# A change to a kernel

A Trainium2 kernel in raw Bass. Each change is traced through the code before it is run; then its result is given, and at the end why.

## The inputs

From the reference program:

~~~python
kernel_name = 'mk_adaln_d1_jaxref_r8_395dfc'
_drawn_inputs = setup_inputs
def setup_inputs(seed: int=0):
    np.random.seed(seed)
    _w = jnp.asarray
    def _L0_attn_setup():
        import jax, jax.numpy as jnp
        import numpy as np
        HEADS = 16
        KV_HEADS = 4
        DIM_HEAD = 64
        SCALE = DIM_HEAD ** (-0.5)
        def _rotate_half(x):
            x1, x2 = jnp.split(x, 2, axis=-1)
            return jnp.concatenate((-x2, x1), axis=-1)
        def _rope_freqs(n, d):
            inv_freq = 1.0 / 10000.0 ** (jnp.arange(0, d, 2, dtype=jnp.float32) / d)
            freqs = jnp.einsum('i,j->ij', jnp.arange(n, dtype=jnp.float32), inv_freq)
            return jnp.concatenate((freqs, freqs), axis=-1)
        key = jax.random.key(seed)
        ks = jax.random.split(key, 4)
        b, n, dim = (2, 256, 128)
        inner = HEADS * DIM_HEAD
        s = dim ** (-0.5)
        return {'x': jax.random.normal(ks[0], (b, n, dim), jnp.float32), 'Wq': jax.random.normal(ks[1], (dim, inner), jnp.float32) * s, 'Wkv': jax.random.normal(ks[2], (dim, DIM_HEAD * KV_HEADS * 2), jnp.float32) * s, 'Wo': jax.random.normal(ks[3], (inner, dim), jnp.float32) * s, 'bo': jnp.zeros((dim,), jnp.float32)}
    _L0_attn_in = _L0_attn_setup()
    def _L0_ffn_setup():
        import jax, jax.numpy as jnp
        import numpy as np
        def _binarize(w):
            alpha = jax.lax.stop_gradient(jnp.mean(jnp.abs(w), axis=1, keepdims=True))
            bw = alpha * jnp.sign(w)
            return w + jax.lax.stop_gradient(bw - w)
        key = jax.random.key(seed)
        k1, k2, k3, k4, k5 = jax.random.split(key, 5)
        D, H = (128, 512)
        x = jax.random.normal(k1, (64, 196, D), dtype=jnp.float32)
        w1 = jax.random.normal(k2, (H, D), dtype=jnp.float32) * 0.02
        b1 = jax.random.normal(k3, (H,), dtype=jnp.float32) * 0.02
        w2 = jax.random.normal(k4, (D, H), dtype=jnp.float32) * 0.02
        b2 = jax.random.normal(k5, (D,), dtype=jnp.float32) * 0.02
        return {'x': x, 'w1': w1, 'b1': b1, 'w2': w2, 'b2': b2}
    _L0_ffn_in = _L0_ffn_setup()
    _L0_c = _w((lambda *s: np.random.randn(*s).astype(np.float32) * 0.05)(16, 128))
    _L0_wmod = _w((lambda *s: np.random.randn(*s).astype(np.float32) * 0.05)(128, 6 * 128) * 128 ** (-0.5))
    _d = {'L0_attn_x': _L0_attn_in['x'], 'L0_attn_Wq': _L0_attn_in['Wq'], 'L0_attn_Wkv': _L0_attn_in['Wkv'], 'L0_attn_Wo': _L0_attn_in['Wo'], 'L0_attn_bo': _L0_attn_in['bo'], 'L0_ffn_w1': _L0_ffn_in['w1'], 'L0_ffn_b1': _L0_ffn_in['b1'], 'L0_ffn_w2': _L0_ffn_in['w2'], 'L0_ffn_b2': _L0_ffn_in['b2'], 'L0_c': _L0_c, 'L0_wmod': _L0_wmod}
    _x0 = _d['L0_attn_x']
    _d['L0_attn_x'] = jax.random.normal(jax.random.fold_in(jax.random.key(seed), 1), (16, 256, 128), dtype=_x0.dtype)
    del _x0
    return _d
def setup_inputs(seed=0):
    import zlib
    import numpy as np
    out = dict(_drawn_inputs(seed))
    spreads = {'L0_attn_bo': (0.0, 0.325)}
    factors = {'L0_ffn_w1': 6.708, 'L0_ffn_b1': 8.0, 'L0_ffn_w2': 6.502, 'L0_ffn_b2': 8.0}
    for name, (base, spread) in spreads.items():
        noise = np.random.default_rng([zlib.crc32(name.encode()), seed]).standard_normal(out[name].shape)
        drawn = base * np.exp(spread * noise) if base else spread * noise
        out[name] = jnp.asarray(drawn.astype(out[name].dtype))
    for name, factor in factors.items():
        out[name] = (out[name] * factor).astype(out[name].dtype)
    return out
~~~

## The kernel

This version passes the check below. Parts that the changes do not touch are left out, as marked.

~~~python
from contextlib import ExitStack
import numpy as np
import concourse.bass as bass
from concourse import mybir
F32 = mybir.dt.float32
F32R = mybir.dt.float32r
ALU = mybir.AluOpType
ACT = mybir.ActivationFunctionType
AX = mybir.AxisListType
P = 128
B, N, D = 16, 256, 128
C = N // P
HEADS, KV, DH = 16, 4, 64
GROUP = HEADS // KV
INNER = HEADS * DH
PAIRS = HEADS // 2
QK = HEADS + KV
WIDE = (HEADS + 2 * KV) * DH
FF = 512
# ... lines 20 to 36 stand in the diff
QKV_ORDER = [(0, 2), (1, 2), (0, 0), (1, 0), (0, 1), (1, 1)]
def unit_banks():
    banks, turn = [], 0
# ... lines 40 to 46 stand in the diff
        banks.append(turn % 4)
        turn += 1
    return banks
UNIT_BANK = unit_banks()
TAIL_BANK = {u: (u[1] % 2 if u[0] == "bc" else int(u[0] == "zT")) for u in OUT_UNITS}
# ... lines 52 to 58 stand in the diff
        self.number = 2 * t + odd if isinstance(t, int) else None
    def __getattr__(self, name):
        return self.holds.get(name, False)
    def count(self, per, more, batch=0):
        return self.t * (2 * per) + (per * (self.odd + batch) + more)
    def batch(self, ahead):
        return self.t * 2 + (self.odd + ahead)
    def par(self, ahead):
        return (self.odd + ahead) % 2
def attention_steps(eng, body):
    body(Step(-1, 1, prep=True, norm=True))
    body(Step(0, 0, attn=True, prep=True, norm=True))
    with eng.Fori(0, B // 2 - 2) as t:
        body(Step(t, 1, attn=True, prep=True, out=True, norm=True))
        body(Step(t, 2, attn=True, prep=True, out=True, norm=True))
    body(Step(B // 2 - 2, 1, attn=True, prep=True, out=True, norm=True))
    body(Step(B // 2 - 2, 2, attn=True, prep=True, out=True, norm=True))
    body(Step(B // 2 - 1, 1, attn=True, out=True))
    body(Step(B // 2, 0, out=True, tail=True))
def mlp_steps(eng, body, first=False):
# ... lines 79 to 81 left out
    if first:
# ... lines 83 to 92 left out
        mlp_step(n // 2, n % 2)
def has(st, u):
    return st.out if u in OUT_UNITS else st.attn if u in LATE_UNITS else st.prep
def ahead(u):
# ... lines 97 to 111 stand in the diff
    return [u[1:] for _, u in units(st, s if end else s - 1) if u[0] == "qkv"]
def nth_unit(st, place):
    mine = sum(has(st, u) for _, u in ALL_UNITS[:place + 1])
    every, late, out = len(ALL_UNITS), len(LATE_UNITS), len(OUT_UNITS)
    first = every - out - late
    if st.number == -1:
        return mine
    if st.number == 0:
        return first + mine
    if st.tail:
        return first + (every - out) + (B - 2) * every + late + out + mine
    return st.count(every, first + (every - out) - every + mine)
def bank(st, place):
    return TAIL_BANK[ALL_UNITS[place][1]] if st.tail else UNIT_BANK[place]
def last_in_bank(st, place):
    for k in range(place - 1, -1, -1):
        if has(st, ALL_UNITS[k][1]) and bank(st, k) == bank(st, place):
            return ALL_UNITS[k][1], 0
    if st.number == -1:
        return None
    before = Step(0, 0, prep=not st.tail, attn=st.number != 0, out=st.number != 0)
    for k in range(len(ALL_UNITS) - 1, -1, -1):
        if UNIT_BANK[k] == bank(st, place) and has(before, ALL_UNITS[k][1]):
            assert st.tail or ALL_UNITS[k][1] not in OUT_UNITS
            return ALL_UNITS[k][1], 1
def adaln_layer(nc, x, wq, wkv, wo, bo, w1, b1, w2, b2, c, wmod, cos, sin, out):
    ctx = ExitStack()
    with ctx:
        def sb(name, shape, dt=F32):
            return ctx.enter_context(nc.sbuf_tensor(name, shape, dt))
        def sem(name):
            return ctx.enter_context(nc.semaphore(name))
        ident = sb("ident", [P, P])
        ident_r = sb("ident_r", [P, P], F32R)
        minus_half = sb("minus_half", [P, C])
        xa = sb("xa", [P, B, C, D])
        w_all = sb("w_all", [P, WIDE])
        w_hi = sb("w_hi", [P, WIDE], F32R)
        w_lo = sb("w_lo", [P, WIDE], F32R)
        wo_sb = sb("wo_sb", [P, PAIRS, D])
        cos_sb = sb("cos_sb", [P, C, DH])
        sin_sb = sb("sin_sb", [P, C, DH])
        w1_sb = sb("w1_sb", [P, KF, D])
        w2_sb = sb("w2_sb", [P, FF])
        alpha1 = sb("alpha1", [P, KF])
        alpha2 = sb("alpha2", [P, 1])
        b1_sb = sb("b1_sb", [P, KF])
        b2_sb = sb("b2_sb", [P, 1])
        bo_sb = sb("bo_sb", [P, 1])
# ... lines 161 to 167 stand in the diff
        ga_bo = sb("ga_bo", [P, B])
        gb_alpha = sb("gb_alpha", [P, B])
        gb_b2 = sb("gb_b2", [P, B])
        stats = sb("stats", [P, C, 6])
        pause = sb("pause", [P, 1])
        mean_var = sb("mean_var", [P, C, 2])
        var_eps = sb("var_eps", [P, C])
        rstd = sb("rstd", [P, C])
        xn = sb("xn", [P, C, D])
        h_t = sb("h_t", [P, N])
        h_hi = [sb(f"h_hi{i}", [P, N], F32R) for i in range(2)]
        h_lo = [sb(f"h_lo{i}", [P, N], F32R) for i in range(2)]
        rot_a = [sb(f"rot_a{i}", [P, 8, DH]) for i in range(2)]
        rot_b = [sb(f"rot_b{i}", [P, 8, DH]) for i in range(2)]
        rot_sum = [sb(f"rot_sum{i}", [P, 8, DH]) for i in range(2)]
        qk_rot = sb("qk_rot", [P, C, QK, 2, DH], F32R)
        v_hi = [sb(f"v_hi{i}", [P, C, KV, DH + 1], F32R) for i in range(2)]
        v_lo = [sb(f"v_lo{i}", [P, C, KV, DH + 1], F32R) for i in range(2)]
        k_hi2 = [sb(f"k_hi2{i}", [P, KV, N], F32R) for i in range(2)]
# ... lines 187 to 192 stand in the diff
        probs_lo = [sb(f"probs_lo{i}", [P, C, 2, N], F32R) for i in range(2)]
        o_un = sb("o_un", [DH + 1, PAIRS, 2, N])
        sums = sb("sums", [P, 16])
        recip = sb("recip", [P, 16])
        recip_hi = sb("recip_hi", [P, 16], F32R)
        recip_lo = sb("recip_lo", [P, 16], F32R)
        recip_parts = [sb(f"recip_parts{i}", [P, N], F32R) for i in range(2)]
        select = sb("select", [P, PAIRS, DH], F32R)
        o_t = sb("o_t", [P, PAIRS, N])
        z_sb = sb("z_sb", [P, N])
        s1t = sb("s1t", [P, KF, P], F32R)
        sign1 = probs[0][:, 0, :, :].rearrange("p h (k d) -> p (h k) d", k=2)
        sign2 = probs[0][:, 1, :, :].rearrange("p h i -> p (h i)")
        s2t = w_all[:, 0:FF].rearrange("p (k f) -> p k f", k=KF)
# ... lines 207 to 213 stand in the diff
        score_ps, o_ps, unit_ps = banks("score_ps", 2), banks("o_ps", 2), banks("unit_ps", 4)
        mlp_xt_ps, mlp_zt_ps, ff1_ps = score_ps[0], score_ps[1], [unit_ps[2:4], unit_ps[0:2]]
        x0_in, x_in, wq_in, wo_in, rope_in = sem("x0_in"), sem("x_in"), sem("wq_in"), sem("wo_in"), sem("rope_in")
        c_in, wmod_in, ffw_in, bias_in = sem("c_in"), sem("wmod_in"), sem("ffw_in"), sem("bias_in")
        consts_ready, ident_zero, ident_ready = sem("consts_ready"), sem("ident_zero"), sem("ident_ready")
        w_hi_ready, w_lo_ready = sem("w_hi_ready"), sem("w_lo_ready")
# ... lines 220 to 224 left out
        unit_full = sem("unit_full")
        ln_stats, ln_aggr, ln_var, ln_rstd, ln_out = (
            sem("ln_stats"), sem("ln_aggr"), sem("ln_var"), sem("ln_rstd"), sem("ln_out"))
# ... lines 228 to 233 left out
        neg_max_zero, max_ready, max_t_ready = sem("neg_max_zero"), sem("max_ready"), sem("max_t_ready")
# ... lines 235 to 240 left out
        z_ready, x2_ready = sem("z_ready"), sem("x2_ready")
# ... lines 242 to 246 left out
            sem("s2r_ready"), sem("g_hi_ready"), sem("pool_g_lo_ready"), sem("dve_g_lo_ready"))
        y_out = [sem(f"y_out{i}") for i in range(2)]
        block = ctx.enter_context(nc.Block())
        @block.sync
# ... lines 251 to 257 stand in the diff
            sp.dma_start(sin_sb[:, :, :], sin.rearrange("(c p) d -> p c d", p=P)).then_inc(rope_in, 16)
            sp.dma_start(bo_sb[:, :], bo.rearrange("(p o) -> p o", o=1)).then_inc(bias_in, 16)
            sp.dma_start(b2_sb[:, :], b2.rearrange("(p o) -> p o", o=1)).then_inc(bias_in, 16)
            for k in range(KF):
                sp.dma_start(b1_sb[:, k:k + 1], b1[k * P:(k + 1) * P].rearrange("(p o) -> p o", o=1)).then_inc(bias_in, 16)
            sp.dma_start(w1_sb[:, :, :], w1.rearrange("(k p) d -> p k d", p=P)).then_inc(ffw_in, 16)
            sp.dma_start(w2_sb[:, :], w2).then_inc(ffw_in, 16)
            for b in range(1, B, 5):
                sp.dma_start(xa[:, b:b + 5, :, :], x[b:b + 5].rearrange("b (c p) d -> p b c d", p=P)).then_inc(x_in, 16)
            sp.dma_start(wo_sb[:, :, :], wo.rearrange("(s p) n -> p s n", p=P)).then_inc(wo_in, 16)
            def high_parts(st, quarter, batch):
                sp.wait_ge(q_ready, st.count(8, 2 * quarter + 2, batch))
                sp.dma_start(q_him[quarter % 2][0:DH, :, :].bitcast(F32),
                             q_hilo[st.par(batch)][0:DH, 4 * quarter:4 * quarter + 4, :].bitcast(F32)).then_inc(q_him_in[quarter], 16)
            def maxima(st, quarter, batch):
                sp.wait_ge(max_t_ready, st.count(4, quarter + 1, batch))
                sp.dma_start(q_him[quarter % 2][DH:DH + 1, :, :].bitcast(F32).rearrange("o h (c i) -> o (h c) i", c=C),
                             neg_max_t[quarter % 2][:, :].bitcast(F32)).then_inc(q_him_in[quarter], 16)
            def gather_sums(st, half, batch):
                sp.wait_ge(o_un_ready, st.count(8, 4 * half + 4, batch))
                sp.dma_start(sums[:, :], o_un[DH:DH + 1, 4 * half:4 * half + 4, :, :]
                             .rearrange("o s h (b t) -> o (s h b) t", t=16)).then_inc(sums_in[half], 16)
            def spread_reciprocals(st, half, batch):
                sp.wait_ge(recip_lo_ready, st.count(2, half + 1, batch))
                for first, part in ((0, recip_hi), (32, recip_lo)):
                    sp.dma_start(recip_parts[half][first:first + PAIRS, :].bitcast(F32).rearrange("h (b t) -> h b t", t=16),
                                 part[:, :].bitcast(F32)).then_inc(recip_in[half], 16)
            def step(st):
                if st.attn:
# ... lines 287 to 304 left out
            with sp.Fori(0, B // 2) as t:
                for odd in range(2):
                    sp.wait_ge(y_ready, t * 2 + (odd + 1))
                    sp.dma_start(out[bass.ds(t * 2 + odd, 1)].rearrange("b (c p) d -> p (b c) d", p=P),
                                 y_sb[odd][:, :, :]).then_inc(y_out[odd], 16)
            for odd in range(2):
                sp.wait_ge(y_out[odd], 16 * (B // 2))
        @block.gpsimd
        def _(pool):
            pool.memset(ident[:, :], 0.0).then_inc(ident_zero, 1)
# ... lines 315 to 318 left out
            for i in range(2):
                pool.memset(v_hi[i][:, :, :, DH:DH + 1].bitcast(F32), 1.0)
                pool.memset(v_lo[i][:, :, :, DH:DH + 1].bitcast(F32), 0.0).then_inc(consts_ready, 1)
# ... lines 322 to 338 left out
            def step(st):
                for s in range(PAIRS):
                    if st.norm and s == STATISTICS_AT + 1:
                        rsqrt(st.count(1, 1, 2))
                    for place, w in slot_order(st, s):
                        if w == ("scores", 1):
                            for jc in range(2 if s in ON_POOL else 1):
                                pool.wait_ge(probs_ready, st.count(16, 2 * s + jc + 1))
# ... lines 347 to 362 left out
            def mlp_step(st):
                if st.norm and st.number != -2:
                    rsqrt(st.count(1, B + 1, 2))
                if st.ff2:
                    pool.wait_ge(g_hi_ready, st.count(1, 1, -1))
                    pool.tensor_tensor(g_lo[st.par(-1)][:, 0:3, :], g_sb[st.par(-1)][:, 0:3, :],
                                       g_hi[st.par(-1)][:, 0:3, :].bitcast(F32), ALU.subtract).then_inc(pool_g_lo_ready, 1)
# ... lines 370 to 372 left out
        def _(act):
# ... lines 374 to 376 left out
            act.activation(w_hi[:, :], w_all[:, :], ACT.Copy).then_inc(w_hi_ready, 1)
            act.wait_ge(c_t_ps, 1)
            act.activation(c_t[:, :], o_ps[0][:, 0:B], ACT.Copy).then_inc(c_t_ready, 1)
            act.wait_ge(mod_shifts, 1)
            act.wait_ge(ident_ready, 1)
            act.activation(ident_r[:, :], ident[:, :], ACT.Copy).then_inc(ident_r_ready, 1)
            def unit(st, place, u):
                kind, ps, par = u[0], unit_ps[bank(st, place)], st.par(ahead(u))
                if kind in ("s", "zT", "bc") or (kind == "qkv" and u[2] != 2) or u == ("yT", 0):
                    return
                act.wait_ge(unit_full, nth_unit(st, place))
                if kind == "xT":
                    b = st.batch(1)
                    act.activation(h_t[:, :], ps[:, 0:N], ACT.Identity, scale=mod[:, 1, bass.ds(b, 1)],
                                   bias=mod[:, 0, bass.ds(b, 1)]).then_inc(h_ready, 1)
                    act.wait_ge(h_ready, st.count(1, 1, 1))
                    act.activation(h_hi[0][:, :], h_t[:, :], ACT.Copy).then_inc(h_hi_ready, 1)
                if kind == "qkv":
                    act.activation(v_hi[par][:, u[1], :, 0:DH],
                                   ps[:, 256:512].rearrange("p (g d) -> p g d", g=KV), ACT.Copy).then_inc(v_hi_ready, 1)
                if kind == "kt":
                    high = ps[0:DH, :].rearrange("p (g i) -> p g i", g=2)
                    for half in range(2):
                        act.activation(k_hi2[par][half * DH:half * DH + DH, 2 * u[1]:2 * u[1] + 2, :], high,
                                       ACT.Copy).then_inc(k_hi_ready, 1)
                    act.activation(k_lo1[par][0:DH, 2 * u[1]:2 * u[1] + 2, :],
                                   ps[DH:P, :].rearrange("p (g i) -> p g i", g=2), ACT.Copy).then_inc(k_lo_ready, 1)
                if kind == "qt":
                    act.activation(q_hilo[par][:, 2 * u[1]:2 * u[1] + 2, :],
                                   ps[:, :].rearrange("p (h i) -> p h i", h=2), ACT.Copy).then_inc(q_ready, 1)
                if kind == "mT":
                    quarter = u[1]
                    if st.number != (-1, 0, None, None)[quarter]:
                        act.wait_ge(q_him_in[(quarter - 2) % 4], st.count(32, -32 if quarter < 2 else 0, ahead(u) + 1))
                    act.activation(neg_max_t[quarter % 2][:, :], ps[0:4 * C, 0:P], ACT.Copy).then_inc(max_t_ready, 1)
                if kind == "yT":
                    b = st.batch(-1)
                    act.activation(z_sb[:, :], ps[:, 0:N], ACT.Identity, scale=mod[:, 2, bass.ds(b, 1)],
                                   bias=ga_bo[:, bass.ds(b, 1)]).then_inc(z_ready, 1)
# ... lines 416 to 420 left out
            def signs():
                for half in range(2):
                    act.activation(select[32 * half:32 * half + 32, :, :],
                                   ident[0:32, 0:PAIRS].unsqueeze(2).broadcast_to([32, PAIRS, DH]), ACT.Copy).then_inc(select_ready, 1)
# ... lines 425 to 431 left out
            def mlp_step(st):
# ... lines 433 to 443 left out
                if st.store:
                    b, par = st.batch(-2), st.par(0)
# ... lines 446 to 453 left out
            def step(st):
                for s in range(PAIRS):
                    for place, w in slot_order(st, s):
                        if place is not None:
                            unit(st, place, w)
                        elif w[0] == "scores":
                            jc = w[1]
                            act.wait_ge(scores_full, st.count(16, 2 * s + jc + 1))
                            act.activation(probs[s % 2][:, jc, :, :].rearrange("p h i -> p (h i)"),
                                           score_ps[jc][:, :], ACT.Exp, scale=SCALE)
                            act.activation(probs_hi[s % 2][:, jc, :, :].rearrange("p h i -> p (h i)"),
                                           score_ps[jc][:, :], ACT.Exp, scale=SCALE).then_inc(probs_ready, 1)
# ... lines 466 to 481 left out
        def _(dve):
            def row(b, ch):
                return xa[:, bass.ds(b, 1), ch, :].rearrange("p b d -> p (b d)")
            def statistics(done, b):
                for ch in range(C):
                    ins = dve.bn_stats(stats[:, ch, :], row(b, ch))
                ins.then_inc(ln_stats, 1)
                dve.wait_ge(ln_stats, done)
                dve.memset(pause[:, :], 0.0)
                for ch in range(C):
                    ins = dve.bn_aggr(mean_var[:, ch, :], stats[:, ch, :])
                ins.then_inc(ln_aggr, 1)
                dve.wait_ge(ln_aggr, done)
                dve.tensor_scalar(var_eps[:, :], mean_var[:, :, 1], EPS, None, ALU.add).then_inc(ln_var, 1)
            def normalise_tokens(done, b):
                dve.wait_ge(ln_rstd, done)
                for ch in range(C):
                    ins = dve.tensor_scalar(xn[:, ch, :], row(b, ch), mean_var[:, ch, 0:1], rstd[:, ch:ch + 1],
                                            ALU.subtract, ALU.mult)
                ins.then_inc(ln_out, 1)
            dve.memset(select[64:P, :, :].bitcast(F32), 0.0).then_inc(select_ready, 1)
            for i in range(2):
                dve.memset(recip_parts[i][:, :].bitcast(F32), 0.0)
                dve.memset(k_lo1[i][DH:DH + 1, :, :].bitcast(F32), 1.0).then_inc(consts_ready, 1)
# ... lines 506 to 509 left out
            dve.wait_ge(silu_steps, 1)
            dve.reciprocal(c_silu[:, :], c_silu[:, :]).then_inc(silu_steps, 1)
            dve.wait_ge(silu_steps, 2)
            dve.tensor_tensor(c_silu[:, :], c_sb[:, :], c_silu[:, :], ALU.mult).then_inc(silu_ready, 1)
# ... lines 514 to 521 stand in the diff
            for k in (1, 4):
                ins = dve.tensor_scalar(mod[:, k, :], mod[:, k, :], 1.0, None, ALU.add)
            ins.then_inc(mod_shifts, 1)
            def unit(st, place, u):
                kind, ps, par = u[0], unit_ps[bank(st, place)], st.par(ahead(u))
                if kind in ("kt", "qt", "mT", "yT"):
                    return
                dve.wait_ge(unit_full, nth_unit(st, place))
                if kind == "xT":
                    dve.wait_ge(h_hi_ready, st.count(1, 1, 1))
                    dve.tensor_tensor(h_lo[0][:, :], h_t[:, :], h_hi[0][:, :].bitcast(F32), ALU.subtract).then_inc(h_lo_ready, 1)
                if kind == "qkv":
                    ch, n = u[1:]
                    k, heads = QKV_ORDER.index((ch, n)), 4 if n == 2 else 8
                    if n == 2:
                        dve.wait_ge(v_hi_ready, st.count(2, ch + 1, 1))
                        dve.tensor_tensor(v_lo[par][:, ch, :, 0:DH], ps[:, 256:512].rearrange("p (g d) -> p g d", g=KV),
                                          v_hi[par][:, ch, :, 0:DH].bitcast(F32), ALU.subtract)
                    if st.number != -1 or k >= 2:
                        dve.wait_ge(rot_summed, st.count(6, k - 1, 1))
                    raw = ps[:, 0:heads * DH].rearrange("p (h d) -> p h d", h=heads)
                    halves = ps[:, 0:heads * DH].rearrange("p (h t d) -> p h t d", h=heads, t=2)
                    dve.tensor_tensor(rot_a[k % 2][:, 0:heads, :], raw,
                                      cos_sb[:, ch:ch + 1, :].broadcast_to([P, heads, DH]), ALU.mult)
                    dve.tensor_tensor(rot_b[k % 2][:, 0:heads, :].rearrange("p h (t d) -> p h t d", t=2),
                                      halves[:, :, ::-1, :],
                                      sin_sb[:, ch:ch + 1, :].broadcast_to([P, heads, DH])
                                      .rearrange("p h (t d) -> p h t d", t=2), ALU.mult).then_inc(rot_parts, 1)
                if kind == "s":
# ... lines 551 to 557 stand in the diff
                        ins = dve.tensor_tensor(o_t[h * DH:h * DH + DH, u[1], :], o_un[0:DH, u[1], h, :],
                                                ps[h * DH:h * DH + DH, 0:N], ALU.mult)
                    ins.then_inc(o_t_ready, 1)
                if kind == "zT":
                    b = st.batch(-1)
                    dve.tensor_tensor(xa[:, bass.ds(b, 1), :, :].rearrange("p b c d -> p (b c) d"),
                                      ps[:, 0:N].rearrange("p (c d) -> p c d", c=C),
                                      xa[:, bass.ds(b, 1), :, :].rearrange("p b c d -> p (b c) d"),
                                      ALU.add).then_inc(x2_ready, 1)
# ... lines 567 to 574 left out
            def gates():
                dve.wait_ge(bias_in, 16 * (2 + KF))
                for n, k in enumerate((2, 5)):
# ... lines 578 to 588 left out
            def alphas():
                dve.wait_ge(ffw_in, 32)
                dve.tensor_reduce(alpha1[:, :], w1_sb[:, :, :], AX.X, ALU.add, apply_absolute_value=True)
                dve.tensor_reduce(alpha2[:, :], w2_sb[:, :], AX.X, ALU.add, apply_absolute_value=True).then_inc(alpha_raw, 1)
                dve.wait_ge(alpha_raw, 1)
                dve.tensor_scalar(alpha1[:, :], alpha1[:, :], 1.0 / D, None, ALU.mult)
                dve.tensor_scalar(gb_alpha[:, :], mod[:, 5, :], alpha2[:, 0:1], 1.0 / FF, ALU.mult, ALU.mult).then_inc(alpha_ready, 1)
            def mlp_step(st):
                if st.norm and st.number != -2:
                    statistics(st.count(1, B + 1, 2), st.batch(2))
                if st.ff2:
                    dve.wait_ge(gelu_done, st.count(KF, 0))
                    dve.tensor_copy(g_hi[st.par(-1)][:, :, :], g_sb[st.par(-1)][:, :, :]).then_inc(g_hi_ready, 1)
                if st.mod:
                    dve.wait_ge(mlp_h_ready, st.count(1, 1, 1))
                    dve.tensor_copy(h_hi[st.par(1)][:, :], h_t[:, :]).then_inc(mlp_h_hi_ready, 1)
# ... lines 605 to 610 left out
                if st.ff2:
                    dve.wait_ge(g_hi_ready, st.count(1, 1, -1))
                    dve.tensor_tensor(g_lo[st.par(-1)][:, 3, :], g_sb[st.par(-1)][:, 3, :],
                                      g_hi[st.par(-1)][:, 3, :].bitcast(F32), ALU.subtract).then_inc(dve_g_lo_ready, 1)
                if st.store:
                    b, par = st.batch(-2), st.par(0)
                    dve.wait_ge(mlp_zt_full, st.count(1, 1, -2))
                    if st.number not in (2, 3):
                        dve.wait_ge(y_out[par], st.t * 16 + -16)
# ... lines 620 to 622 left out
            def step(st):
                for s in range(PAIRS):
# ... lines 625 to 637 left out
                    if st.attn and s not in ON_POOL:
                        dve.wait_ge(probs_ready, st.count(16, 2 * s + 2))
                        dve.tensor_tensor(probs_lo[s % 2][:, 1, :, :], probs[s % 2][:, 1, :, :],
                                          probs_hi[s % 2][:, 1, :, :].bitcast(F32), ALU.subtract).then_inc(dve_lo_ready, 1)
# ... lines 642 to 650 left out
        def _(pe):
            pe.wait_ge(ident_ready, 1)
            pe.wait_ge(silu_ready, 1)
            pe.transpose(o_ps[0][:, 0:B], c_silu[:, :], ident[0:B, 0:B]).then_inc(c_t_ps, 1)
            pe.wait_ge(c_t_ready, 1)
            pe.wait_ge(wmod_in, 16)
            for k in range(6):
                ins = pe.matmul(o_ps[1][:, k * B:(k + 1) * B], wmod_sb[:, k * D:(k + 1) * D], c_t[:, :], start=True, stop=True)
            ins.then_inc(mod_ps, 1)
            def wait_for_reader(st, u, back):
                kind, of = u[0], ahead(u) - back
                if kind == "xT":
                    pe.wait_ge(h_ready, st.count(1, 1, of))
                if kind == "qkv":
                    pe.wait_ge(rot_parts, st.count(6, QKV_ORDER.index(u[1:]) + 1, of))
                if kind == "kt":
                    pe.wait_ge(k_lo_ready, st.count(2, u[1] + 1, of))
                if kind == "qt":
# ... lines 669 to 671 left out
                if kind == "mT":
                    pe.wait_ge(max_t_ready, st.count(4, u[1] + 1, of))
                if kind == "bc":
                    pe.wait_ge(o_t_ready, st.count(8, u[1] + 1, of))
                if kind == "yT":
# ... lines 677 to 691 stand in the diff
                        pe.wait_ge(h_lo_ready, st.count(1, 1, 1))
                        if st.number == -1:
                            pe.wait_ge(w_lo_ready, 1)
                    own, cols = slice(ch * P, (ch + 1) * P), slice(n * 512, (n + 1) * 512)
                    pe.matmul(ps[:, :], h_hi[0][:, own], w_hi[:, cols], start=True, stop=False)
                    pe.matmul(ps[:, :], h_hi[0][:, own], w_lo[:, cols], start=False, stop=False)
# ... lines 698 to 716 stand in the diff
                        pe.wait_ge(q_ready, st.count(8, h // 2 + 1, ahead(u)))
                    if h % 8 == 0:
                        pe.wait_ge(k_hi_ready, st.count(4, h // 4 + 2, ahead(u)))
                    for ch in range(C):
                        ins = pe.matmul(ps[:, ch * N:(ch + 1) * N], q_hilo[par][:, h, ch * P:(ch + 1) * P],
# ... lines 722 to 728 stand in the diff
                        pe.wait_ge(recip_in[half], st.count(32, 32, ahead(u)))
                    ins = pe.matmul(ps[:, 0:N], select[:, 2 * (u[1] % 4):2 * (u[1] % 4) + 2, :].rearrange("k h d -> k (h d)"),
                                    recip_parts[half][:, :], start=True, stop=True)
                if kind == "yT":
                    pe.wait_ge(o_t_ready, st.count(8, 0))
                    own = slice(u[1] * P, (u[1] + 1) * P)
                    for s in range(PAIRS):
# ... lines 736 to 745 stand in the diff
                    pe.wait_ge(k_lo_ready, st.count(2, s // 4 + 1))
                if s % 2 == 0 and jc == 0:
                    pe.wait_ge(q_him_in[s // 2], st.count(32, 32))
                if st.number != 0 or s > 0:
                    pe.wait_ge(probs_ready, st.count(16, k - 1))
                js, hs, ps = slice(jc * P, (jc + 1) * P), slice(2 * s, 2 * s + 2), score_ps[jc]
                pe.matmul(ps[:, :], k_hi2[par][:, g, js],
                          q_hilo[par][:, hs, :].rearrange("p h i -> p (h i)"), start=True, stop=False)
                pe.matmul(ps[:, :], k_lo1[par][:, g, js],
                          q_him[s // 2 % 2][:, s % 2 * 2:s % 2 * 2 + 2, :].rearrange("p h i -> p (h i)"),
                          start=False, stop=True).then_inc(scores_full, 1)
            def product_with_v(st, s, part):
                pair, par = (s - 1) % 8, st.par(0 if s >= 1 else -1)
                i, g = pair % 2, 2 * pair // GROUP
                if part == 0:
# ... lines 761 to 780 stand in the diff
                for k in range(KF):
                    pe.transpose(score_ps[0][:, k * P:(k + 1) * P], sign1[:, k, :], ident[:, :])
                for k in range(KF):
                    ins = pe.transpose(score_ps[1][:, k * P:(k + 1) * P], sign2[:, k * P:(k + 1) * P], ident[:, :])
                ins.then_inc(sign_ps, 1)
            def mlp_step(st):
                if st.number == -2:
                    pe.wait_ge(probs_ready, 2 * B * PAIRS)
                if st.number == 0:
# ... lines 790 to 794 left out
                if st.number == 1:
                    pe.wait_ge(x2_ready, B)
                    pe.wait_ge(o_un_ready, B * PAIRS)
                if st.ff1:
                    pe.wait_ge(mlp_h_lo_ready, st.count(1, 1))
                    if st.number not in (0, 1):
                        pe.wait_ge(gelu_done, st.count(KF, 0, -1))
                    for k in range(KF):
                        into = ff1_ps[st.par(0)][k // 2][:, (k % 2) * N:(k % 2) * N + N]
                        pe.matmul(into, s1t[:, k, :], h_hi[st.par(0)][:, :], start=True, stop=False)
                        ins = pe.matmul(into, s1t[:, k, :], h_lo[st.par(0)][:, :], start=False, stop=True)
                    ins.then_inc(ff1_done, 1)
                if st.store:
                    pe.wait_ge(mlp_z_ready, st.count(1, 1, -2))
                    if st.number != 2:
                        pe.wait_ge(y_ready, st.count(1, 0, -2))
                    for ch in range(C):
                        ins = pe.transpose(mlp_zt_ps[:, ch * P:(ch + 1) * P], z_sb[:, ch * P:(ch + 1) * P], ident[:, :])
                    ins.then_inc(mlp_zt_full, 1)
                if st.norm:
                    pe.wait_ge(ln_out, st.count(1, B + 1, 2))
                    if st.number != -2:
                        pe.wait_ge(mlp_h_ready, st.count(1, 0, 2))
                    for ch in range(C):
                        ins = pe.transpose(mlp_xt_ps[:, ch * P:(ch + 1) * P], xn[:, ch, :], ident[:, :])
                    ins.then_inc(mlp_xt_full, 1)
                if st.ff2:
                    if st.number == 1:
                        pe.wait_ge(s2r_ready, 1)
                    if st.number not in (1, 2):
                        pe.wait_ge(mlp_z_ready, st.count(1, 0, -2))
                    for part, g in enumerate((g_hi, g_lo)):
                        if part == 0:
# ... lines 828 to 831 left out
                        for k in range(KF):
                            ins = pe.matmul(o_ps[st.par(-1)][:, 0:N], s2r[:, k, :], g[st.par(-1)][:, k, :],
                                            start=(part, k) == (0, 0), stop=(part, k) == (1, KF - 1))
                    ins.then_inc(ff2_done, 1)
            def step(st):
                if st.number == 0:
                    pe.wait_ge(consts_ready, 5)
                    pe.wait_ge(select_ready, 3)
# ... lines 840 to 848 stand in the diff
                            product_with_v(st, s, w[1])
                    if st.number == -1 and s == SIGNS_AT:
                        signs()
                    if st.tail and s == 1:
                        mlp_steps(pe, mlp_step, first=True)
# ... lines 854 to 857 left out
def rotary_tables():
    inv_freq = (1.0 / 10000.0 ** (np.arange(0, DH, 2, dtype=np.float32) / np.float32(DH))).astype(np.float32)
    freqs = np.arange(N, dtype=np.float32)[:, None] * inv_freq[None, :]
    cos, sin = np.cos(freqs), np.sin(freqs)
    return (np.concatenate([cos, cos], 1).astype(np.float32), np.concatenate([-sin, sin], 1).astype(np.float32))
def kernel(**inputs):
# ... lines 864 to 870 left out
    out = nc.dram_tensor("out_x", (B, N, D), F32, kind="ExternalOutput").ap()
# ... lines 872 to 874 left out
~~~

## The check

Each version is built for the chip and then run in the instruction-level simulator with its race detector on. The run must end, and the outputs must be finite and agree with the reference within bounds. A version can fail by a data race, a semaphore race, a deadlock, NaN or inf, wrong values, a read of memory that it has not written, or a refusal by the build. The simulator fills memory that was never written with NaN and refuses most reads of bytes that still belong to an earlier tile.

## Change 1, to the kernel above

~~~diff
--- before.py
+++ after.py
@@ -20,17 +20,36 @@
 KF = FF // P
 SCALE = DH ** -0.5
 EPS = 1e-5
-UNITS = [
-    [("s", 4), ("s", 5), ("s", 6), ("s", 7), ("xT", 0), ("qt", 4), ("mT", 1)],
-    [("qkv", 0, 2), ("s", 8), ("qkv", 1, 2), ("qt", 5), ("s", 9)],
-    [("s", 10), ("s", 11), ("qkv", 0, 0), ("qt", 6), ("mT", 2)],
-    [("s", 12), ("qkv", 1, 0), ("bc", 4), ("bc", 5), ("kt", 0), ("qt", 7)],
-    [("bc", 6), ("bc", 7), ("s", 13), ("s", 14), ("s", 15), ("yT", 0), ("mT", 3)],
-    [("yT", 1), ("kt", 1), ("qkv", 0, 1), ("qt", 0), ("qt", 1)],
-    [("s", 0), ("s", 1), ("s", 2), ("s", 3), ("qkv", 1, 1), ("mT", 0), ("zT", 0)],
-    [("bc", 0), ("bc", 1), ("bc", 2), ("qt", 2), ("qt", 3), ("bc", 3)],
+SLOTS = [
+    "S0 s4 S1 s5 m s6 m s7 m xT0 m xT0 m qt4 m qt4 qt4 qt4 mT1",
+    "S0 qkv02 S1 m qt5 m qt5 m qt5 m qt5 m s8 m qkv12 s9",
+    "S0 s10 S1 s11 m qt6 m qt6 m qt6 m qt6 m qkv00 m mT2",
+    "S0 bc4 S1 bc5 m qt7 m qt7 m qt7 m qt7 m s12 m qkv10",
+    "S0 bc6 S1 bc7 m s13 m kt0 m kt0 m kt0 m kt0 m s14 s15 yT0 mT3",
+    "S0 qkv01 S1 m qt0 m qt0 m qt0 m qt0 m qt1 m yT1 qt1 qt1 qt1",
+    "S0 s0 S1 s1 m s2 m s3 m kt1 m kt1 m kt1 m kt1 qkv11 zT0 zT0 mT0",
+    "S0 bc0 S1 bc1 m qt2 m qt2 m qt2 m qt2 m qt3 m qt3 qt3 qt3 bc2 bc3",
 ]
-ALL_UNITS = [(slot, u) for slot, units in enumerate(UNITS) for u in units]
+def parsed(slots):
+    found = []
+    for text in slots:
+        words, slot, product = text.split(), [("un",)], 0
+        for n, word in enumerate(words):
+            kind = word.rstrip("0123456789")
+            number = word[len(kind):]
+            if kind == "S":
+                slot.append(("scores", int(number)))
+            elif kind == "m":
+                slot.append(("pv", product))
+                product += 1
+            else:
+                name = (kind, *map(int, number)) if kind == "qkv" else (kind, int(number))
+                slot.append(("part", name, words[:n].count(word), word not in words[n + 1:]))
+        found.append(slot)
+    return found
+ORDER = parsed(SLOTS)
+ALL_UNITS = [(slot, w[1]) for slot, order in enumerate(ORDER) for w in order if w[0] == "part" and w[3]]
+PLACE = {u: k for k, (_, u) in enumerate(ALL_UNITS)}
 LATE_UNITS = ([("qt", s) for s in range(4, PAIRS)] + [("s", h) for h in range(4, HEADS)] + [("mT", q) for q in range(1, 4)]
               + [("bc", s) for s in range(4)])
 OUT_UNITS = [("bc", s) for s in range(4, PAIRS)] + [("yT", 0), ("yT", 1), ("zT", 0)]
@@ -40,7 +59,7 @@
     for _, u in ALL_UNITS:
         if u == ("yT", 1):
             banks.append(first_half)
-            assert turn - first_turn < 4
+            assert turn - first_turn <= 4
             continue
         if u == ("yT", 0):
             first_half, first_turn = turn % 4, turn
@@ -52,7 +71,6 @@
 STATISTICS_AT, NORMALISE_AT, RECIPROCALS_AT = 4, 6, (5, 2)
 SIGNS_AT = 4
 ON_POOL = (1, 3, 4, 5, 7)
-WORK = [("un",), ("scores", 0), ("scores", 1), ("pv", 0), ("pv", 1), ("pv", 2), ("pv", 3)]
 class Step:
     def __init__(self, t, odd, **holds):
         self.t, self.odd, self.holds = t, odd, holds
@@ -97,15 +115,12 @@
     return -1 if u in OUT_UNITS else 0 if u in LATE_UNITS else 1
 def units(st, slot):
     return [(k, u) for k, (s, u) in enumerate(ALL_UNITS) if s == slot and has(st, u)]
+def slot_parts(st, s):
+    held = {"scores": st.attn, "pv": st.attn if s >= 1 else st.out, "un": st.attn if s >= 2 else st.out}
+    return [w for w in ORDER[s] if (has(st, w[1]) if w[0] == "part" else held[w[0]])]
 def slot_order(st, s):
-    held = {"scores": st.attn, "pv": st.attn if s >= 1 else st.out, "un": st.attn if s >= 2 else st.out}
-    rest, order = units(st, s), []
-    for w in WORK:
-        if held[w[0]]:
-            order.append((None, w))
-            if rest and w[0] in ("scores", "pv"):
-                order.append(rest.pop(0))
-    return order + rest
+    return [(PLACE[w[1]], w[1]) if w[0] == "part" else (None, w)
+            for w in slot_parts(st, s) if w[0] != "part" or w[3]]
 def rotated(st, s, end):
     if end == st.attn or (st.attn and s == 0):
         return []
@@ -161,7 +176,6 @@
         c_sb = sb("c_sb", [B, D])
         c_silu = sb("c_silu", [B, D])
         c_t = sb("c_t", [P, B])
-        wmod_sb = sb("wmod_sb", [P, 6 * D])
         mod = sb("mod", [P, 6, B])
         gate_sign = sb("gate_sign", [P, B])
         gate_abs = sb("gate_abs", [P, B])
@@ -187,6 +201,7 @@
         k_lo1 = [sb(f"k_lo1{i}", [DH + 1, KV, N], F32R) for i in range(2)]
         q_hilo = [sb(f"q_hilo{i}", [P, HEADS, N], F32R) for i in range(2)]
         q_him = [sb(f"q_him{i}", [DH + 1, 4, N], F32R) for i in range(2)]
+        neg_max = sb("neg_max", [P, 4, P], F32R)
         neg_max_t = [sb(f"neg_max_t{i}", [4 * C, P], F32R) for i in range(2)]
         probs = [sb(f"probs{i}", [P, C, 2, N]) for i in range(2)]
         probs_hi = [sb(f"probs_hi{i}", [P, C, 2, N], F32R) for i in range(2)]
@@ -207,7 +222,7 @@
         g_sb, g_hi, g_lo = ([part[i][:, :, :, :].rearrange("p c h i -> p (c h) i") for i in range(2)]
                             for part in (probs, probs_hi, probs_lo))
         s2r = q_hilo[0][:, 0:2, :].rearrange("p a (b d) -> p (a b) d", b=2)
-        neg_max = [w_all[:, 2 * FF + i * P:2 * FF + (i + 1) * P] for i in range(4)]
+        wmod_sb = probs[1][:, :, :, :].rearrange("p c h i -> p (c h i)")[:, 0:6 * D]
         y_sb = [w_all[:, FF + i * C * D:FF + (i + 1) * C * D].rearrange("p (c d) -> p c d", c=C) for i in range(2)]
         def banks(name, n):
             return [ctx.enter_context(nc.psum_tensor(f"{name}{i}", [P, 512], F32)) for i in range(n)]
@@ -251,7 +266,7 @@
         def _(sp):
             sp.dma_start(c_sb[:, :], c).then_inc(c_in, 16)
             sp.dma_start(xa[:, 0, :, :], x[0].rearrange("(c p) d -> p c d", p=P)).then_inc(x0_in, 16)
-            sp.dma_start(wmod_sb[:, :], wmod).then_inc(wmod_in, 16)
+            sp.dma_start(wmod_sb, wmod).then_inc(wmod_in, 16)
             sp.dma_start(w_all[:, 0:INNER], wq).then_inc(wq_in, 16)
             sp.dma_start(w_all[:, INNER:WIDE], wkv).then_inc(wq_in, 16)
             sp.dma_start(cos_sb[:, :, :], cos.rearrange("(c p) d -> p c d", p=P)).then_inc(rope_in, 16)
@@ -514,8 +529,7 @@
             normalise_tokens(1, 0)
             dve.wait_ge(w_hi_ready, 1)
             dve.tensor_tensor(w_lo[:, :], w_all[:, :], w_hi[:, :].bitcast(F32), ALU.subtract).then_inc(w_lo_ready, 1)
-            dve.wait_ge(w_lo_ready, 1)
-            dve.memset(w_all[:, 2 * FF:WIDE], 0.0).then_inc(neg_max_zero, 1)
+            dve.memset(neg_max[:, :, :].bitcast(F32), 0.0).then_inc(neg_max_zero, 1)
             dve.wait_ge(mod_ps, 1)
             dve.tensor_copy(mod[:, :, :], o_ps[1][:, 0:6 * B].rearrange("p (k b) -> p k b", k=6)).then_inc(mod_raw, 1)
             dve.wait_ge(mod_raw, 1)
@@ -551,7 +565,7 @@
                     if st.number == -1 and u[1] == 0:
                         dve.wait_ge(neg_max_zero, 1)
                     first = u[1] % 4 * C
-                    dve.tensor_reduce(neg_max[u[1] // 4][:, first:first + C], ps[:, :].rearrange("p (c j) -> p c j", c=C), AX.X,
+                    dve.tensor_reduce(neg_max[:, u[1] // 4, first:first + C], ps[:, :].rearrange("p (c j) -> p c j", c=C), AX.X,
                                       ALU.max, negate=True).then_inc(max_ready, 1)
                 if kind == "bc":
                     for h in range(2):
@@ -677,15 +691,15 @@
                     pe.wait_ge(z_ready, st.count(1, 1, of))
                 if kind == "zT":
                     pe.wait_ge(x2_ready, st.count(1, 1, of))
-            def unit(st, place, u):
+            def unit(st, place, u, part, last):
                 kind, ps, par = u[0], unit_ps[bank(st, place)], st.par(ahead(u))
                 before = last_in_bank(st, place)
-                if before and u != ("yT", 1):
+                if before and u != ("yT", 1) and part == 0:
                     wait_for_reader(st, *before)
                 if kind == "xT":
-                    pe.wait_ge(ln_out, st.count(1, 1, 1))
-                    for ch in range(C):
-                        ins = pe.transpose(ps[:, ch * P:(ch + 1) * P], xn[:, ch, :], ident[:, :])
+                    if part == 0:
+                        pe.wait_ge(ln_out, st.count(1, 1, 1))
+                    ins = pe.transpose(ps[:, part * P:(part + 1) * P], xn[:, part, :], ident[:, :])
                 if kind == "qkv":
                     ch, n = u[1:]
                     if (ch, n) == QKV_ORDER[0]:
@@ -698,19 +712,18 @@
                     ins = pe.matmul(ps[:, :], h_lo[0][:, own], w_hi[:, cols], start=False, stop=True)
                 if kind in ("kt", "qt"):
                     first = 2 * u[1] + (HEADS if kind == "kt" else 0)
-                    if (st.number, kind, u[1]) == (-1, "kt", 0):
+                    if (st.number, kind, u[1], part) == (-1, "kt", 0, 0):
                         pe.wait_ge(ident_r_ready, 1)
-                    if (kind, u[1]) == ("kt", 0):
+                    if (kind, u[1], part) == ("kt", 0, 0):
                         pe.wait_ge(rot_ready, st.count(6, 2, 1))
-                    if (kind, u[1]) == ("qt", 0):
+                    if (kind, u[1], part) == ("qt", 0, 0):
                         pe.wait_ge(rot_ready, st.count(6, 4, 1))
-                    if (kind, u[1]) == ("qt", 4):
+                    if (kind, u[1], part) == ("qt", 4, 0):
                         pe.wait_ge(rot_ready, st.count(6, 6))
-                    for h in range(2):
-                        for ch in range(C):
-                            ins = pe.matmul(ps[:, h * N + ch * P:h * N + (ch + 1) * P],
-                                            qk_rot[:, ch, first + h, :, :].rearrange("p t d -> p (t d)"),
-                                            ident_r[:, :], start=True, stop=True)
+                    h, ch = part // 2, part % 2
+                    ins = pe.matmul(ps[:, part * P:(part + 1) * P],
+                                    qk_rot[:, ch, first + h, :, :].rearrange("p t d -> p (t d)"),
+                                    ident_r[:, :], start=True, stop=True)
                 if kind == "s":
                     h, g = u[1], u[1] // GROUP
                     if h % 2 == 0:
@@ -722,7 +735,7 @@
                                         k_hi2[par][:, g, :], start=True, stop=True)
                 if kind == "mT":
                     pe.wait_ge(max_ready, st.count(16, 4 * (u[1] + 1), ahead(u)))
-                    ins = pe.transpose(ps[:, 0:P], neg_max[u[1]], ident[:, :])
+                    ins = pe.matmul(ps[:, 0:P], neg_max[:, u[1], :], ident_r[:, :], start=True, stop=True)
                 if kind == "bc":
                     half = u[1] // 4
                     if u[1] % 4 == 0:
@@ -736,10 +749,11 @@
                         ins = pe.matmul(ps[:, own], wo_sb[:, s, :], o_t[:, s, own],
                                         start=s == 0, stop=s == PAIRS - 1)
                 if kind == "zT":
-                    pe.wait_ge(z_ready, st.count(1, 1, -1))
-                    for ch in range(C):
-                        ins = pe.transpose(ps[:, ch * P:(ch + 1) * P], z_sb[:, ch * P:(ch + 1) * P], ident[:, :])
-                ins.then_inc(unit_full, 1)
+                    if part == 0:
+                        pe.wait_ge(z_ready, st.count(1, 1, -1))
+                    ins = pe.transpose(ps[:, part * P:(part + 1) * P], z_sb[:, part * P:(part + 1) * P], ident[:, :])
+                if last:
+                    ins.then_inc(unit_full, 1)
             def scores(st, s, jc):
                 par, g, k = st.par(0), 2 * s // GROUP, 2 * s + jc
                 if s % 4 == 0 and jc == 0:
@@ -761,20 +775,19 @@
                     pe.wait_ge(probs_ready, st.count(16, 2 * s))
                     if st.number != 0 or s >= 3:
                         pe.wait_ge(o_un_ready, st.count(8, s - 2))
-                if part >= 2:
+                if part >= 4:
                     on_pool, every = sum(q <= pair for q in ON_POOL), 8 + len(ON_POOL)
                     batch = 0 if s >= 1 else -1
-                    if part == 3 and pair not in ON_POOL:
+                    if part == 5 and pair not in ON_POOL:
                         pe.wait_ge(dve_lo_ready, st.count(16 - every, pair + 1 - on_pool, batch))
                     else:
-                        last_first = part == 2 and pair in ON_POOL
+                        last_first = part == 4 and pair in ON_POOL
                         pe.wait_ge(pool_lo_ready, st.count(every, pair + 1 + on_pool - last_first, batch))
-                p, v, chunks = [(probs_hi, v_hi, (0, 1)), (probs_hi, v_lo, (0, 1)),
-                                (probs_lo, v_hi, (0,)), (probs_lo, v_hi, (1,))][part]
-                for jc in chunks:
-                    ins = pe.matmul(o_ps[i][0:DH + 1, :], v[par][:, jc, g, :], p[i][:, jc, :, :].rearrange("p h i -> p (h i)"),
-                                    start=part == 0 and jc == 0, stop=part == 3)
-                if part == 3:
+                p, v = [(probs_hi, v_hi), (probs_hi, v_lo), (probs_lo, v_hi)][part // 2]
+                jc = part % 2
+                ins = pe.matmul(o_ps[i][0:DH + 1, :], v[par][:, jc, g, :], p[i][:, jc, :, :].rearrange("p h i -> p (h i)"),
+                                start=part == 0, stop=part == 5)
+                if part == 5:
                     ins.then_inc(pv_done, 1)
             def signs():
                 pe.wait_ge(signs_ready, 2)
@@ -840,9 +853,9 @@
                     pe.wait_ge(wo_in, 16)
                     pe.wait_ge(signs_t_ready, 2)
                 for s in range(PAIRS):
-                    for place, w in slot_order(st, s):
-                        if place is not None:
-                            unit(st, place, w)
+                    for w in slot_parts(st, s):
+                        if w[0] == "part":
+                            unit(st, PLACE[w[1]], *w[1:])
                         elif w[0] == "scores":
                             scores(st, s, w[1])
                         elif w[0] == "pv":
~~~

### Trace

1. Hunks in order.
- `UNITS` becomes `SLOTS`, parsed into `ORDER`, `ALL_UNITS` (a unit stands at its last part) and `PLACE`.
- `unit_banks` relaxes its assert from `< 4` to `<= 4`.
- `WORK` is dropped, and `slot_order` is rebuilt on a new `slot_parts`.
- `wmod_sb` moves from its own 3 KiB into `probs[1]`.
- `neg_max` moves from `w_all` to its own F32R tensor [P,4,P], 2 KiB.
- The `w_lo_ready` wait of DVE and the memset of `w_all` become a memset of `neg_max`.
- The `tensor_reduce` destination is renamed.
- PE `unit` takes `part, last`; xT, kt, qt and zT issue one matmul per part, and mT becomes an F32R matmul.
- `product_with_v` goes from four parts to six.
- The PE step loop walks `slot_parts`.

2. Part counts. Slot 0 has `m` after s5, s6, s7, xT0, xT0 and qt4, so 6. Slots 1, 2 and 3 have four around a qt and two more, 6 each. Slot 4 has m s13, four around kt0, m s14: 6. Slot 5 has four around qt0, m qt1, m yT1: 6. Slots 6 and 7 have 6 each too. Every qt and kt occurs 4 times, xT0 and zT0 twice. `start=part == 0`, `stop=part == 5` and the `pv_done` increment at part 5 agree with six parts.

3. pv waits. Parts 0 and 1 read probs_hi with v_hi, parts 2 and 3 probs_hi with v_lo, parts 4 and 5 probs_lo chunks 0 and 1. The old parts 2 and 3 held the low-part waits; they are now at 4 and 5. The counts are unchanged, so this holds.

4. `wmod_sb` in `probs[1]`. Columns 0:768 of 1024. The DMA writes them, PE waits `wmod_in` 16 and reads them in the preamble. The first Exp into `probs[1]` is at s = 1 of step 0, behind `scores_full`, which PE raises after those matmuls; TensorE matmuls complete in program order. The sign views lie in `probs[0]`. No overlap appears.

5. Removed wait on `w_lo_ready`. Does anything write `w_all` while DVE still reads it for `w_lo`? The old memset there is gone. `s2t` is written around the signs; its writer lines are left out, but its source in `score_ps[1]` comes from PE after the qkv units of step -1, which wait `w_lo_ready` 1. `y_sb` comes later still.

6. `neg_max`. The memset raises `neg_max_zero`, and the first reduce waits for it. The reduce fills 8 columns of each quarter, and mT reads 128 columns, the rest zero. `ident_r` is gated by `ident_r_ready` at kt0 of step -1, earlier in PE order than mT0. Rounding the maximum to F32R only shifts the softmax, and `neg_max_t` was F32R already. The reduce now has an F32R output with `ALU.max`, which does not accumulate a sum; the Trainium skill does not say whether a builder check objects.
Rewriting a quarter of `neg_max` is separated from its mT by a batch. s4 of the next step rewrites quarter 1 after PE issued s4, which follows the earlier mT1 in PE order, and DVE waits `unit_full`.

7. Several parts with `start=True` in one bank: each matmul fills its own columns and none accumulates further. By the Trainium skill's PSUM page `first_mm` clears bits, not data, so earlier parts survive. yT is different: it accumulates over eight matmuls, but all eight of one half are issued together.

8. Does the relaxed assert matter? Near yT, `ALL_UNITS` runs, by last part: yT0, mT3, then in slot 5 qkv01, qt0, yT1, qt1. Let yT0 have turn T.
- yT0 takes bank T%4, `first_half` = T%4, and turn becomes T+1.
- mT3 takes T+1, qkv01 T+2, qt0 T+3, and turn becomes T+4.
- yT1 takes `first_half`; T+4 - T = 4 meets `<= 4`. The old `< 4` would have refused it.
- qt1 takes (T+4)%4 = T%4, the very bank of yT0 and yT1.

9. Is qt1 issued wholly after yT1? The slot text is `"... m qt1 m yT1 qt1 qt1 qt1"`. `slot_parts` keeps words in text order, so PE issues (qt1, part 0, last False), pv 5, then yT1, then qt1 parts 1 to 3. Part 0 precedes yT1 although the place of qt1 follows it.

10. What does PE wait for at qt1 part 0? `before = last_in_bank(st, place)` scans from `place - 1`, which is yT1. In a step with `out`, `has` is true and the banks are equal, so it returns (("yT", 1), 0). The guard `if before and u != ("yT", 1) and part == 0` holds, so `wait_for_reader` runs `pe.wait_ge(z_ready, st.count(1, 1, of))` with of = ahead - 0 = -1.

11. Numbers for the first such step, `Step(t, 1, ...)` at t = 0: count(1, 1, -1) = 0*2 + (1*(1-1) + 1) = 1, so PE waits for `z_ready` >= 1. Steps -1 and 0 have no `out`, so they raise nothing.
The printed `z_ready` increment is in ACT's `kind == "yT"`; yT0 returns early, so only yT1 reaches it, after `act.wait_ge(unit_full, nth_unit(st, place))`. That count includes the increment of yT1, which PE makes only after qt1 part 0. PE waits on ACT and ACT waits on PE: a closed cycle. A middle trip at t = 3 asks for 7 with 6 given, the same cycle.

12. Could steps -1 and 0 get through? There yT is absent, so qt1 looks further back in its bank, to units issued earlier. kt1, qt2, qt3, xT0 and zT0 have no other unit between their parts, so only qt1 straddles one. ACT and DVE take whole units at their last place, consistent with PE's increment order.

13. Weighing. The cycle at qt1 part 0 is certain on every schedule in the first step with `out`. The F32R reduce output is a lesser doubt, about the build. The forecast is a hang in step 1: PE at `z_ready` 1, ACT at `unit_full` for yT1.

Verdict before the run: it deadlocks (chance of passing: 3 in 100).

### Result

The version deadlocked.

~~~text
DeadlockException: Deadlock detected!
simulate(): machine quiescent with 10 timeline(s) still parked — deadlock:
  Core 0: ACT waits for PE, PE waits for ACT.
  The program has branches, so an instruction said to be still to come may never run.
  Core 0: ACT is stuck at I-5775 (FusedRegOps, just before kernel.py:429): unit_full (Sem128) is 91 and must be >= 92. PE I-3623 (Matmult, kernel.py:734) adds 1 on each pass of its loop, and PE is stuck in that loop at I-3960; 228 more instructions would add to it.
  Core 0: PE is stuck at I-3960 (Matmult, kernel.py:724): z_ready (Sem168) is 0 and must be >= 1. ACT I-1186 (Activation, kernel.py:429) would add 1, but comes 1 instruction after I-5775, where ACT is stuck; 5 more instructions would add to it.
  Core 0: SP is stuck at I-150 (DMACopy, kernel.py:285): q_ready (Sem144) is 17 and must be >= 18. ACT I-1037 (Activation, kernel.py:420) adds 1 on each pass of its loop, and ACT is stuck in that loop at I-5775; 35 more instructions would add to it.
  Core 0: PL is stuck at I-509 (TensorTensor, kernel.py:362): probs_ready (Sem155) is 28 and must be >= 29. ACT I-1004 (Activation, kernel.
~~~

## Trying a fix

Steps 10 and 11 found it. PE's `z_ready` 0 of 1 is qt1's bank wait; ACT's `unit_full` 91 of 92 is yT1 (59 + 33 places). With the banks as they are, the repair must issue every qt1 part after yT1; only slot 5 splits a unit around another.

~~~diff
--- before.py
+++ after.py
@@ -27,5 +27,5 @@
     "S0 bc4 S1 bc5 m qt7 m qt7 m qt7 m qt7 m s12 m qkv10",
     "S0 bc6 S1 bc7 m s13 m kt0 m kt0 m kt0 m kt0 m s14 s15 yT0 mT3",
-    "S0 qkv01 S1 m qt0 m qt0 m qt0 m qt0 m qt1 m yT1 qt1 qt1 qt1",
+    "S0 qkv01 S1 m qt0 m qt0 m qt0 m qt0 m yT1 m qt1 qt1 qt1 qt1",
     "S0 s0 S1 s1 m s2 m s3 m kt1 m kt1 m kt1 m kt1 qkv11 zT0 zT0 mT0",
     "S0 bc0 S1 bc1 m qt2 m qt2 m qt2 m qt2 m qt3 m qt3 qt3 qt3 bc2 bc3",
~~~

PE now raises `unit_full` for yT1 before qt1 waits on `z_ready`, so ACT can answer. `ALL_UNITS`, the banks and all counts stay; slot 5 keeps six products and four qt1 parts. yT0, mT3, qkv01 and qt0 fill four distinct banks, so `<= 4` is sound. The tail's bc4 asks `z_ready` 15, which exists. Remaining doubt: later steps and the MLP never ran, and left-out lines could hide a race. Chance of passing: 88 in 100.

The patched version passed the check.

The run confirms the order: qt1's bank wait now follows the matmuls that let ACT answer it, and the later steps and the MLP finish with accepted values. The patched version was not run on a chip. The patch cures the fault and gives up only qt1's early part before yT1. Nothing in `unit_banks` yet refuses a split unit around a unit of its own bank; a check at first parts belongs there.

## Why change 1 failed

The rule comes from the code: a wait needs an increment that does not itself depend on the waiting engine's later work. Before the change each unit was issued whole at its place, so the unit that `last_in_bank` found had always been issued already, and `"yT", 1` opened slot 5. A chip would hang on the same waits (not run).

The trace in hindsight. The forecast of a deadlock was right. Steps 8 to 11 decided it, and they hold. Step 5 is loose in one detail: `signs()` runs after slot 4 of step -1, so qkv01 and qkv11 come later, and only the first qkv unit waits for `w_lo_ready`; that one wait is enough for its conclusion. Step 5 also rested in part on left-out lines for the writer of `s2t`. Step 6 left open whether the builder accepts the F32R output of the maximum reduce. The failing version was built and simulated, and the patched version passes with the same line, so that doubt is settled for the build and the simulator. The relaxed assert was not itself the fault: the patched version keeps `<= 4` and the distance of 4, and passes.

To carry over. When a unit of work is split into parts issued around other units, check that its bank and its wait still hold at its first part: if they are derived from the last part, as in the failing and the patched version, no unit of the same bank may be issued between the two. Treat a loosened assert on bank distance as the place to redo the rotation by hand.
